# A change to a kernel

A Trainium2 kernel in raw Bass. Each change is traced through the code before it is run; then its result is given, and at the end why.

## The inputs

From the reference program:

~~~python
kernel_name = 'mk_adj_resnorm_d4_adj_r2_87b3a1'
~~~

The reference program's inputs, by name, type and shape:

~~~text
x: float32 [64, 128, 512]
adj: float32 [128, 128]
L0_gnn_bias: float32 [128]
L1_gnn_bias: float32 [512]
L2_gnn_W_lang: float32 [512, 512]
L2_gnn_W_grav: float32 [512, 512]
L2_gnn_W_V: float32 [512, 512]
L2_gnn_W_O: float32 [512, 512]
L2_gnn_gate_logit: float32 []
L2_gnn_log_sigma: float32 []
L3_gnn_bias: float32 [128]
~~~

## The kernel

This version passes the check below. Parts that the changes do not touch are left out, as marked.

~~~python
import concourse.bass as bass
from concourse import mybir
from contextlib import ExitStack, contextmanager
F32 = mybir.dt.float32
F16 = mybir.dt.float16
BF16 = mybir.dt.bfloat16
ALU = mybir.AluOpType
ACT = mybir.ActivationFunctionType
AX_X = mybir.AxisListType.X
ABSMAX = bass.bass_isa.ReduceOp.absmax
RMAX = bass.bass_isa.ReduceOp.max
B, P, N = 64, 128, 512
C = N // P
RUN, BAND = 16, 32
G = 4
NG = B // G
LATE = 2
# ... lines 18 to 25 left out
S_COL = 2.0 ** 15
S_W = 2.0 ** 13
S_AN = 2.0 ** 15
S_SQ = 2.0 ** 6
# ... lines 30 to 35 left out
 NSQ_MAX, SX, SAN, F_B, TMP_A, TMP_B, HALF, TMP_C, PLUS_HALF) = range(25)
NSCAL = 25
def need(eng, sem, value):
    if isinstance(value, int) and value <= 0:
        return
    eng.wait_ge(sem, value)
@contextmanager
def strided(eng, start, end, step):
    with eng.Fori(start // step, end // step) as u:
        yield u * step
def settle(eng, sem, value, idle):
    if isinstance(value, int):
        return need(eng, sem, value)
    eng.wait_ge(sem, value)
    eng.sem_inc(idle, 1)
class Step:
    def __init__(self, i, rem, total):
        self.i, self.rem, self.total = i, rem, total
# ... lines 54 to 59 left out
def pipeline(eng, total, depth, ring, step, ahead=0, special=0):
    head = -(-max(depth + ring, special) // ring) * ring
# ... lines 62 to 77 left out
class Chip:
    def __init__(self, nc, ctx):
        self.nc, self.ctx = nc, ctx
        self.n = 0
        self.taken = []
        self.X = self.sb(ctx, "x_all", [P, B, N])
        self.ident = self.sb(ctx, "ident", [P, P])
        self.ones = self.sb(ctx, "ones", [P, P])
        self.adj = self.sb(ctx, "adj", [P, P])
# ... lines 87 to 89 left out
        self.idle = {e: nc.alloc_semaphore(name=f"idle_{e}") for e in ("sp", "dve", "pool", "act")}
        self.rn_rows = nc.dram_tensor("rn_rows", (B, N), F32, kind="Internal").ap()
    def sb(self, ctx, name, shape, dt=F32):
        self.n += 1
        return ctx.enter_context(self.nc.sbuf_tensor(f"{name}_{self.n}", shape, dt))
    def ps(self, ctx, name, shape=(P, N), dt=F32):
        self.n += 1
        return ctx.enter_context(self.nc.psum_tensor(f"{name}_{self.n}", list(shape), dt))
    def sem(self, name):
        self.n += 1
        self.taken.append(self.nc.alloc_semaphore(name=f"{name}_{self.n}"))
        return self.taken[-1]
    def release_semaphores(self):
        self.nc.clear_and_free_semaphores(self.taken)
        self.taken = []
        self.nc.all_engine_barrier()
    def s(self, k):
        return self.sc[:, k:k + 1]
class Chain:
    def __init__(self, eng, sem):
        self.eng, self.sem, self.n = eng, sem, 0
    def __call__(self, ins):
        self.n += 1
        ins.then_inc(self.sem, 1)
        self.eng.wait_ge(self.sem, self.n)
def upper(d):
    return slice(d * P, N)
class ColumnScales:
    def __init__(self, k, rows_bank, scale, layer, early, tiles):
        self.k, self.scale = k, scale
# ... lines 120 to 131 left out
        self.chain, self.clamped, self.root_r, self.ready, self.stored, self.top = (k.sem(n) for n in (
            "rn_chain", "clamped", "root_ready", "rn_ready", "rn_stored", "nsq_top"))
    def clamp(self, dve):
        k = self.k
        k.nc.vector.tensor_scalar(self.d, self.src, 1.0 / self.scale, 1e-24, ALU.mult, ALU.max).then_inc(self.clamped, 1)
        dve.wait_ge(self.clamped, 1)
        k.nc.vector.tensor_reduce(k.sc[self.rows, NSQ_MAX:NSQ_MAX + 1], self.d, axis=AX_X, op=ALU.max).then_inc(self.top, 1)
    def take_root(self, act):
        act.wait_ge(self.clamped, 1)
        self.k.nc.scalar.activation(self.root, self.d, ACT.Sqrt).then_inc(self.root_r, 1)
    def invert(self, dve):
        dve.wait_ge(self.root_r, 1)
        self.k.nc.vector.reciprocal(self.rn, self.root).then_inc(self.chain, 1)
    def refine(self, dve):
        nc, d, root, rn = self.k.nc, self.d, self.root, self.rn
        dve.wait_ge(self.chain, 1)
        nc.vector.tensor_tensor(root, rn, rn, ALU.mult).then_inc(self.chain, 1)
        dve.wait_ge(self.chain, 2)
        nc.vector.scalar_tensor_tensor(root, d, -0.5 * S_RN, root, ALU.mult, ALU.mult).then_inc(self.chain, 1)
        dve.wait_ge(self.chain, 3)
        nc.vector.scalar_tensor_tensor(rn, root, 1.5 * S_RN, rn, ALU.add, ALU.mult).then_inc(self.ready, 1)
    def store(self, queue):
        queue.wait_ge(self.ready, 1)
        for rows, at in self.runs:
            queue.dma_start(self.k.rn_rows[at], rows).then_inc(self.stored, 16)
    def all_stored(self, eng):
        eng.wait_ge(self.stored, 16 * len(self.runs))
# ... lines 159 to 162 left out
class Operand:
    def __init__(self, k, mix, n, name, regions, sum_col):
        self.k, self.name, self.regions, self.sum_col = k, name, regions, sum_col
        self.scale_col, self.inverse_col = {"wl": (W_WL, M_WL), "wg": (W_WG, M_WG), "m": (W_M, M_M)}[name]
        self.hi, self.lo = mix.w[f"{name}_h"], mix.w[f"{name}_l"]
        self.part, self.q, self.half = mix.part[:, n, :], mix.fro[:, n:n + 1], mix.half[:, n:n + 1]
        self.prod, self.sq, self.sum, self.q_in, self.chain, self.scale_r, self.tmp_r, self.hi_r, self.lo_r = (
            k.sem(f"{name}_{n}") for n in ("product", "squares", "square_sum", "norm_in", "scale_chain", "scale_ready",
                                           "scaled", "hi", "lo"))
# ... lines 172 to 194 left out
        self.k.nc.scalar.activation(self.q, self.sum_col, ACT.Copy, scale=1.0 / (S_F * S_F)).then_inc(self.q_in, 1)
    def scales(self, pool):
# ... lines 197 to 205 left out
        scale = self.k.s(self.scale_col)
# ... lines 207 to 212 left out
    def scale_and_hi_on_vector(self, dve, buf):
        nc = self.k.nc
        dve.wait_ge(self.scale_r, 1)
        for d in range(C):
            for cs, src, scale in self.scaled_pieces(d):
                last = nc.vector.tensor_scalar(buf[:, d, cs], src, scale, None, ALU.mult)
            last.then_inc(self.tmp_r, 1)
        for d in range(C):
            dve.wait_ge(self.tmp_r, d + 1)
            nc.vector.tensor_copy(self.at(self.hi, d, self.cols(d)), buf[:, d, self.cols(d)]).then_inc(self.hi_r, 1)
    def lo_part(self, pool, buf):
        for d in range(C):
            pool.wait_ge(self.hi_r, d + 1)
            pool.tensor_tensor(self.at(self.lo, d, self.cols(d)), buf[:, d, self.cols(d)], self.at(self.hi, d, self.cols(d)),
                               ALU.subtract).then_inc(self.lo_r, 1)
# ... lines 228 to 233 left out
    def lo_direct(self, dve):
        for d in range(C):
            dve.wait_ge(self.hi_r, d + 1 if self.name == "m" else C)
            for cs, src, scale in self.scaled_pieces(d):
                self.k.nc.vector.scalar_tensor_tensor(self.at(self.lo, d, cs), src, scale, self.at(self.hi, d, cs), ALU.mult,
                                                      ALU.subtract).then_inc(self.lo_r, 1)
def packed(banks):
    return [banks[0][:, 0:N], banks[1][:, 0:N - P], banks[2][:, 0:N - 2 * P], banks[1][:, N - P:N]], banks[2][:, N - 1:N]
class MixWeights:
    def __init__(self, k, ctx, w, wl, wg, wv, wo):
        self.k, self.w = k, w
        self.a, self.b = (k.sb(ctx, n, [P, C, N]) for n in ("weights_a", "weights_b"))
        self.sources = {"wl": wl, "wg": wg, "wv": wv, "wo": wo}
        self.win = {}
        self.part = k.sb(ctx, "part_sq", [P, 3, C])
# ... lines 249 to 254 stand in the diff
        for h, half in enumerate(halves):
            sp.dma_start(half.rearrange("p (c n) -> p c n", c=C // 2),
                         self.sources["wv"][h * 2 * P:(h + 1) * 2 * P].rearrange("(c p) n -> p c n", p=P)
# ... lines 258 to 285 stand in the diff
                column = lambda t: t.rearrange("(p o) -> p o", o=1)
                single = lambda t: t.rearrange("(a b) -> a b", a=1).broadcast_to([P, 1])
                for q in range(PARTS):
                    sp.dma_start(k.X[:, per * q:per * (q + 1), :],
                                 x[per * q:per * (q + 1)].rearrange("b l n -> l b n")).then_inc(x_in[q], 16)
                    if q == 1:
                        mix.load(sp, "wl", mix.a)
                    if q == 0:
                        sp.dma_start(k.adj[:], adj).then_inc(small_in, 16)
                        sp.dma_start(k.bias0[:], column(b0)).then_inc(small_in, 16)
                        sp.dma_start(k.bias3[:], column(b3)).then_inc(small_in, 16)
                        sp.dma_start(k.s(GATE), single(gate)).then_inc(small_in, 16)
                        sp.dma_start(k.s(SIG), single(logsig)).then_inc(small_in, 16)
# ... lines 299 to 304 stand in the diff
                pool.wait_ge(zeroed, 1)
                pool.memset(unit_col[:, RUN - 1:RUN], 1.0).then_inc(consts, 1)
                pool.memset(k.ones[:], 1.0).then_inc(consts, 1)
# ... lines 308 to 310 left out
                pool.wait_ge(zeroed, 2)
                pool.affine_select(out=k.ident[:], in_=k.ident[:], compare_op=ALU.not_equal, fill=1.0, base=0,
                                   pattern=[[-1, P]], channel_multiplier=1).then_inc(consts, 1)
# ... lines 314 to 321 stand in the diff
                nc.scalar.activation(k.s(SIG), k.s(SIG), ACT.Exp, scale=-2.0)
                nc.scalar.activation(k.s(GATE), k.s(GATE), ACT.Exp, scale=-1.0)
                for q in range(PARTS):
                    if q == 6:
# ... lines 326 to 338 stand in the diff
                for b in range(B):
                    half, i = b // (2 * RUN), b % (2 * RUN) // 2
# ... lines 341 to 347 stand in the diff
                    if b == 7:
                        pe.wait_ge(mix.win["wl"], 16)
                    if b in (7, 11, 15, 19):
# ... lines 351 to 356 stand in the diff
                dve.wait_ge(small_in, 80)
                nc.vector.tensor_reduce(k.s(M_ADJ), k.adj[:], axis=AX_X, op=ALU.max,
                                        apply_absolute_value=True).then_inc(mx, 1)
                dve.wait_ge(mxall, 1)
                ch(nc.vector.tensor_scalar(k.s(M_ADJ), k.s(M_ADJ), 1e-18, 1.0 / S_W, ALU.max, ALU.mult))
                ch(nc.vector.reciprocal(k.s(W_ADJ), k.s(M_ADJ)))
                tokens.on_vector(k, dve, ch, w2_r)
                dve.wait_ge(sums, B // 2)
                early.clamp(dve)
# ... lines 366 to 516 stand in the diff
    ranks_set, copied, tr, simsum, dsum, open_r, masked, rounds, a_ready, ch_s, scale_r = (k.sem(n) for n in (
        "ranks_set", "copied", "transposed", "sim_sum", "diag_added", "open_columns", "masked", "rounds", "a_ready", "chain",
        "column_scale"))
    SIM = 1.0 / (S_RN * S_RN * B)
    st, sd_r, search, cnt_b, bad_in, bad_row, bad_seen, pick = (k.sem(n) for n in (
        "stats", "deviation", "search", "counts_b", "worst_rows", "worst_in_row", "worst_seen", "pick"))
    STEPS = 6
    MIDDLE = TOPK - 4
    HALF_C = C // 2
    with ExitStack() as ctx:
        raw, sim = ops.kept, ops.sim
# ... lines 528 to 544 left out
        with nc.Block() as block:
            @block.scalar
            def _(act):
                for i in range(C // 2):
                    nc.scalar.activation(raw[:, i, :], pair[i][:], ACT.Copy, scale=SIM).then_inc(copied, 1)
                if mix:
                    for c in range(C):
# ... lines 552 to 554 left out
                        nc.scalar.activation(mix.a[:, c, :], pair[c][:], ACT.Copy).then_inc(mix.woT_c, 1)
# ... lines 556 to 565 left out
                nc.scalar.activation(delta[:], mvs[:, :, 1], ACT.Sqrt).then_inc(sd_r, 1)
# ... lines 567 to 590 left out
            def _(pe):
                def worst_to_row():
                    pe.wait_ge(bad_in, 1)
                    nc.tensor.matmul(dr[0:1, P:2 * P], worst[:], k.ident[:], start=True, stop=True,
                                     skip_group_check=True).then_inc(bad_row, 1)
                def add_degrees(i):
                    pe.wait_ge(a_ready, i + 1)
                    for c in range(C):
                        nc.tensor.matmul(dr[:, c:c + 1], raw[:, i, c * P:(c + 1) * P], k.ones[:, 0:1],
                                         start=(i == 0 and c == 0), stop=(i == C - 1), skip_group_check=True)
# ... lines 601 to 603 left out
                for i in range(C):
                    need(pe, simsum, i - 1)
                    for j in range(C):
# ... lines 607 to 613 stand in the diff
                                                       k.ident[:])
                        last.then_inc(mix.woT_d, 1)
                    pe.wait_ge(mix.win["wg"], 16)
# ... lines 617 to 620 left out
                    pe.wait_ge(mix.win["wv"], 32)
# ... lines 622 to 629 left out
                    pe.wait_ge(mix.m.q_in, 1)
# ... lines 631 to 644 left out
            def _(pool):
# ... lines 646 to 652 left out
                for i in range(C):
                    pool.wait_ge(dsum, i + 1)
                    pool.affine_select(out=work[:, i, :], in_=sim[:, i, :], fill=SENT, **off_diagonal(i)).then_inc(open_r, 1)
# ... lines 656 to 664 left out
            def _(dve):
# ... lines 666 to 691 left out
                def search_step(it):
                    base = it * STEPS + 1
# ... lines 694 to 763 left out
        k.sem(n) for n in (
            "x_hi", "x_lo", "xw_done", "xw_hi", "xw_lo", "out_done", "out_biased", "added", "stats", "moments", "moments2",
            "rstd", "factor1", "shift2", "y_hi", "y_lo", "mix_done", "normed2"))
# ... lines 767 to 770 left out
    an_h, an_l, wa_h, wa_l, kept, sim, dr = ops.an_h, ops.an_l, ops.wa_h, ops.wa_l, ops.kept, ops.sim, ops.degrees
    with ExitStack() as ctx:
        xh, xl = (k.sb(ctx, n, [P, 2, N], F16) for n in ("xh", "xl"))
        wh, wl = (k.sb(ctx, n, [P, 2, N], F16) for n in ("xwh", "xwl"))
# ... lines 775 to 785 left out
        R, depth = 4, 10
        X = k.X
# ... lines 788 to 989 left out
def propagate(k, ops, bias, out, ahead):
# ... lines 991 to 997 left out
    an_h, an_l, wa_h, wa_l, kept, sim, dr = ops.an_h, ops.an_l, ops.wa_h, ops.wa_l, ops.kept, ops.sim, ops.degrees
    stored = [k.sem(f"stored{i}") for i in range(4)]
    with ExitStack() as ctx:
        xh, xl = (k.sb(ctx, n, [P, 2, N], F16) for n in ("xh", "xl"))
        wh, wl = (k.sb(ctx, n, [P, 2, N], F16) for n in ("xwh", "xwl"))
# ... lines 1003 to 1011 left out
        R, depth = 4, 7
        X = k.X
        H = ahead.COUNT + ahead.MORE
# ... lines 1015 to 1192 left out
    def __init__(self, k, ctx, homes=None):
        self.an_h, self.an_l = (k.sb(ctx, n, [P, C, N], F16) for n in ("an_h", "an_l"))
        self.wa_h, self.wa_l = (k.sb(ctx, n, [P, P], F16) for n in ("wa_h", "wa_l"))
        self.kept, self.sim = homes or (k.sb(ctx, n, [P, C, N]) for n in ("kept", "sim"))
        self.degrees = k.ps(ctx, "degrees")
class MixHead:
    def __init__(self, k, ctx):
        self.k = k
        self.xT = k.sb(ctx, "xT0", [P, 2, G, C, P], F16)
        self.tl = k.sb(ctx, "tl", [P, 2, C, N], F16)
        self.homes = (self.xT[:].rearrange("p h j d t -> p (h j d t)").bitcast(F32).rearrange("p (c n) -> p c n", c=C),
                      self.tl[:].rearrange("p h c n -> p (h c n)").bitcast(F32).rearrange("p (c n) -> p c n", c=C))
    def begin(self):
        self.hi_r, self.lo_r, self.landed = (self.k.sem(n) for n in ("head_hi", "head_lo", "head_transposed"))
    def take_hi(self, act, j):
        self.k.nc.scalar.activation(self.tl[:, 0, j, :], self.k.X[:, j, :], ACT.Copy, scale=S_LN).then_inc(self.hi_r, 1)
# ... lines 1209 to 1218 left out
class TokenWeights:
    def __init__(self, k, ctx, b1):
        self.b1 = b1
        self.w2 = k.sb(ctx, "w2", [P, P])
        self.w2h, self.w2l = (k.sb(ctx, n, [P, P], F16) for n in ("w2h", "w2l"))
        self.b1b = k.sb(ctx, "b1_bcast", [P, N])
        self.b1p = k.sb(ctx, "b1_parts", [P, N], BF16)
        self.take3 = k.sb(ctx, "take_parts", [P, P], BF16)
        self.eps = k.sb(ctx, "eps", [P, 2])
    def on_vector(self, k, dve, ch, done):
# ... lines 1229 to 1238 left out
    def on_pool(self, k, pool, weights, arrived):
# ... lines 1240 to 1244 left out
        for row in (0, 32, 64):
# ... lines 1246 to 1259 left out
class LastGroup:
    def __init__(self, k, ctx, ahead):
        self.k, self.first = k, B - G
# ... lines 1263 to 1266 left out
        self.sq = ahead.hi[:, 2 * G:4 * G].rearrange("p j n -> p (j n)").bitcast(F32)
        self.sq_hi, self.sq_lo = ahead.hi[:, 0:G], ahead.lo[:, 0:G]
        self.bn_r, self.mv_r, self.rs_r, self.ln_r, self.sq_r, self.hi_r, self.lo_r, self.sums, self.pick_r = (k.sem(n) for n in (
            "last_stats", "last_moments", "last_rstd", "last_normed", "last_squares", "last_sq_hi", "last_sq_lo",
            "last_sums", "last_pick"))
    def square(self, j):
        return self.sq[:, j * N:(j + 1) * N]
    def moments(self, dve, js):
        nc = self.k.nc
        for j in js:
            nc.vector.bn_stats(self.bn[:, j, :], self.k.X[:, self.first + j, :]).then_inc(self.bn_r, 1)
        for j in js:
            dve.wait_ge(self.bn_r, j + 1)
            nc.vector.bn_aggr(self.mv[:, j, :], self.bn[:, j, :]).then_inc(self.mv_r, 1)
    def scales(self, pool):
# ... lines 1282 to 1293 left out
    def normalise(self, act):
        act.wait_ge(self.rs_r, 4)
        for j in range(G):
            x = self.k.X[:, self.first + j, :]
            self.k.nc.scalar.activation(x, x, ACT.Identity, scale=self.rs[:, 0, j:j + 1],
                                        bias=self.rs[:, 1, j:j + 1]).then_inc(self.ln_r, 1)
    def squares(self, act, js):
        nc = self.k.nc
        for j in js:
            act.wait_ge(self.ln_r, j + 1)
            nc.scalar.activation(self.square(j), self.k.X[:, self.first + j, :], ACT.Square,
                                 scale=S_SQ ** 0.5).then_inc(self.sq_r, 1)
            act.wait_ge(self.sq_r, j + 1)
            nc.scalar.activation(self.sq_hi[:, j, :], self.square(j), ACT.Copy).then_inc(self.hi_r, 1)
    def low_parts(self, pool):
        for j in range(G):
            pool.wait_ge(self.hi_r, j + 1)
            pool.tensor_tensor(self.sq_lo[:, j, :], self.square(j), self.sq_hi[:, j, :], ALU.subtract).then_inc(self.lo_r, 1)
    def add_sums(self, pe, rows_bank):
# ... lines 1313 to 1319 left out
class EarlyProjections:
    COUNT, MORE = 16, 2
    def __init__(self, k, ctx):
        self.w = k.sb(ctx, "adj_scaled", [P, P])
        self.minus = k.sb(ctx, "minus_ident", [P, P], F16)
        self.hi, self.lo = (k.sb(ctx, n, [P, self.COUNT + self.MORE, N], F16) for n in ("early_xwh", "early_xwl"))
    def on_vector(self, k, ch):
        nc = k.nc
        ch(nc.vector.tensor_scalar(k.s(TMP_C), k.s(SX), k.s(W_ADJ), S_EVAC, ALU.mult, ALU.mult))
        ch(nc.vector.tensor_scalar(self.w[:], k.adj[:], k.s(TMP_C), None, ALU.mult))
        ch(nc.vector.tensor_scalar(self.minus[:], k.ident[:], -1.0, None, ALU.mult))
    def begin(self, k, first, banks):
        self.k = k
        self.projected, self.hi_r, self.less_hi, self.lo_r = (k.sem(n) for n in (
            "early_projected", "early_hi", "early_less_hi", "early_lo"))
        self.banks = [first] + [banks[(b - 1) % C] for b in range(1, self.COUNT)]
    def resume(self, k, banks):
        self.more_projected, self.more_hi, self.more_less, self.more_lo = (k.sem(n) for n in (
# ... lines 1338 to 1345 left out
    def subtract_more(self, pe, n):
        pe.wait_ge(self.more_hi, n + 1)
        self.k.nc.tensor.matmul(self.more_banks[n][:], self.minus[:], self.hi[:, self.COUNT + n, :], start=False, stop=True,
                                skip_group_check=True).then_inc(self.more_less, 1)
    def take_more(self, act, n):
        act.wait_ge(self.more_projected, n + 1)
        self.k.nc.scalar.activation(self.hi[:, self.COUNT + n, :], self.more_banks[n][:], ACT.Copy).then_inc(self.more_hi, 1)
        act.wait_ge(self.more_less, n + 1)
        self.k.nc.scalar.activation(self.lo[:, self.COUNT + n, :], self.more_banks[n][:], ACT.Copy).then_inc(self.more_lo, 1)
    def project(self, pe, b):
        need(pe, self.lo_r, b - C + 1)
        for c in range(C):
            cs = slice(c * P, (c + 1) * P)
            last = self.k.nc.tensor.matmul(self.banks[b][:, cs], self.k.X[:, b, cs], self.w[:], start=(c == 0), stop=False,
                                           skip_group_check=True)
        last.then_inc(self.projected, 1)
    def subtract(self, pe, b):
        pe.wait_ge(self.hi_r, b + 1)
        self.k.nc.tensor.matmul(self.banks[b][:], self.minus[:], self.hi[:, b, :], start=False, stop=True,
                                skip_group_check=True).then_inc(self.less_hi, 1)
    def take_hi(self, act, b):
        act.wait_ge(self.projected, b + 1)
        self.k.nc.scalar.activation(self.hi[:, b, :], self.banks[b][:], ACT.Copy).then_inc(self.hi_r, 1)
    def take_lo(self, act, b):
        act.wait_ge(self.less_hi, b + 1)
        self.k.nc.scalar.activation(self.lo[:, b, :], self.banks[b][:], ACT.Copy).then_inc(self.lo_r, 1)
# ... lines 1372 to 1381 stand in the diff
    (xs_hi, xs_lo, xt_in, tl_d, tl_h, tl_l, tg_d, tg_h, tg_l, gl_d, gg_d, tl_c, tg_c, diag_r, dd_r, bc_d, sum_r, mask_r, u_r, e_r,
     k_r, kt_in, kt_h, kt_l, v_d, v_h, v_l, o_d, o_u, bn_r, mv_r, rs_r, nm_r, ln_r, sq_r, sq_h, sq_l, ns_d, ksm, msk_r, consts,
     diag_pow, unit_ready, cleared) = (
        k.sem(n) for n in (
# ... lines 1386 to 1388 left out
            "out_added", "stats", "moments", "rstd", "shift", "normed", "sq_ready", "sq_hi", "sq_lo", "sums_done", "k_chain",
            "mask_ready", "constants", "length_pow", "unit_col_ready", "top_cleared"))
    with ExitStack() as ctx:
        xT = [head.xT, k.sb(ctx, "xT1", [P, 2, G, C, P], F16)]
        tg_hi, tg_lo, v_hi, v_lo = (k.sb(ctx, n, [P, C, N], F16) for n in ("tg_h", "tg_l", "v_h", "v_l"))
        tl_hi, tl_lo = head.tl[:, 0], head.tl[:, 1]
        kT = k.sb(ctx, "kT", [P, 2, G, P], F16)
        dd, gs, es = (k.sb(ctx, n, [P, N]) for n in ("dd", "gs", "es"))
        kernels = dd[:].bitcast(F16)
# ... lines 1398 to 1403 left out
        sq = k.sb(ctx, "sq", [P, N])
# ... lines 1405 to 1407 left out
        pick_r = k.sem("pick_ready")
# ... lines 1409 to 1417 left out
        tiles = xT[0][:].rearrange("p h j d t -> p (h j d t)").bitcast(F32)
        early = ColumnScales(k, rows_bank, S_SQ, 3, True, [tiles[:, i * N:(i + 1) * N] for i in range(3)])
        with nc.Block() as block:
# ... lines 1421 to 1439 left out
            def _(pe):
# ... lines 1441 to 1456 left out
                def gram(slot, bank, t_h, t_l, done):
# ... lines 1458 to 1466 left out
                def norm_sums(g):
# ... lines 1468 to 1471 left out
                    for part in range(2):
                        for j in range(G):
                            last = nc.tensor.matmul(rows_bank[j * BAND:(j + 1) * BAND, :], pick[:], (sq_hi, sq_lo)[part][:, j, :],
                                                    start=(isinstance(g, int) and g == 0 and part == 0), stop=False,
                                                    skip_group_check=True)
# ... lines 1477 to 1777 left out
def build(nc, x, adj, b0, b1, wl, wg, wv, wo, gate, logsig, b3, out):
    with ExitStack() as ctx:
        k = Chip(nc, ctx)
        with ExitStack() as parts:
            w = {f"{n}_{h}": k.sb(parts, f"{n}_{h}", [P, C, N] if n == "m" else [P, TRIANGLE], F16)
                 for n in ("wl", "wg", "m") for h in "hl"}
            head = MixHead(k, parts)
            with ExitStack() as layer:
                ops = GraphOperands(k, layer, head.homes)
                tokens = TokenWeights(k, layer, b1)
# ... lines 1788 to 1796 stand in the diff
            rows_bank = k.ps(ctx, "rows_bank")
            kernel_mix(k, w, rows_bank, head)
            k.release_semaphores()
# ... lines 1800 to 1806 stand in the diff
def kernel(**inputs):
    import numpy as _np
# ... lines 1809 to 1819 left out
    args.append(nc.dram_tensor("out_0_dram", (B, P, N), F32, kind="ExternalOutput").ap())
# ... lines 1821 to 1823 left out
~~~

## The check

Each version is built for the chip and then run in the instruction-level simulator with its race detector on. The run must end, and the outputs must be finite and agree with the reference within bounds. A version can fail by a data race, a semaphore race, a deadlock, NaN or inf, wrong values, a read of memory that it has not written, or a refusal by the build. The simulator fills memory that was never written with NaN and refuses most reads of bytes that still belong to an earlier tile.

## Change 1, to the kernel above

~~~diff
--- before.py
+++ after.py
@@ -249,6 +249,8 @@
         self.fro, self.half = (k.sb(ctx, n, [P, 3]) for n in ("squared_norm", "half_scale"))
     def load(self, sp, name, buf):
         sp.dma_start(buf[:], self.sources[name].rearrange("(c p) n -> p c n", p=P)).then_inc(self.win[name], 16)
+    def load_rows(self, sp, name, buf, c):
+        sp.dma_start(buf[:, c, :], self.sources[name][c * P:(c + 1) * P, :]).then_inc(self.win[name], 16)
     def load_value_weights(self, sp, ops):
         halves = [t[:].rearrange("p c n -> p (c n)").bitcast(F32) for t in (ops.an_h, ops.an_l)]
         self.value = [halves[c // 2][:, c % 2 * N:(c % 2 + 1) * N] for c in range(C)]
@@ -258,28 +260,129 @@
                          ).then_inc(self.win["wv"], 16)
     def arrive(self, *names):
         self.win = {n: self.k.sem(f"{n}_in") for n in names}
-    def during_load(self, ctx):
-        self.arrive("wl")
-        self.lang = Operand(self.k, self, 0, "wl", *packed([self.k.ps(ctx, f"u{i}") for i in range(3)]))
+    def during_load(self, banks):
+        self.arrive("wl", "wg", "wo", "wv")
+        self.lang = Operand(self.k, self, 0, "wl", *packed(banks[0:3]))
     def during_topk(self, pair, diag, spare, tp0, tp1):
         regions, _ = packed([diag, spare, tp1])
         self.grav = Operand(self.k, self, 1, "wg", regions, tp1[:, N - 1:N])
         self.m = Operand(self.k, self, 2, "m", [bank[:] for bank in pair], tp0[:, N - 1:N])
         self.woT_d, self.woT_c = self.k.sem("woT_done"), self.k.sem("woT_copied")
-def load_x(k, x, adj, b0, b3, gate, logsig, mix, rows_bank, tiles, tokens):
+class Similarity:
+    R = 4
+    def __init__(self, k, rows_bank, scale, layer, banks, buffers, late_tiles, shared):
+        self.k, self.layer, self.shared = k, layer, shared
+        self.pair, self.diag = banks
+        self.rnb, self.unit, self.hi, self.lo = buffers
+        self.late = ColumnScales(k, rows_bank, scale, layer, False, late_tiles)
+        self.split = B // 2 if layer == 0 else B - LATE * G
+        self.rn_in = [k.sem(f"rn_in{r}") for r in range(self.R)]
+        self.unit_ready, self.hi_ready, self.lo_even, self.lo_odd, self.gram_done = (k.sem(n) for n in (
+            "unit_ready", "hi_ready", "lo_even_ready", "lo_odd_ready", "gram_done"))
+        self.gmax_all, self.top_r, self.top_root, self.weights_r = (k.sem(n) for n in (
+            "gmax_all", "top_ready", "top_root", "weights_chain"))
+    def lo_of(self, r):
+        return self.lo_odd if r % 2 else self.lo_even
+    def lo_count(self, base, r):
+        return base // 2 + r // 2 + 1
+    def load(self, sp, base):
+        for r in range(self.R):
+            if not isinstance(base, int) or base > 0:
+                settle(sp, self.unit_ready, base + r - self.R + 1, self.k.idle["sp"])
+            row = base + r if self.layer == 0 else B - self.R - base + r
+            sp.dma_start(self.rnb[:, r, :], self.k.rn_rows[row].partition_broadcast(P)).then_inc(self.rn_in[r], 16)
+    def take_unit(self, dve, base, r, start=False):
+        b = base + r
+        dve.wait_ge(self.rn_in[r], (base // self.R + 1) * 16)
+        if not start:
+            dve.wait_ge(self.hi_ready, b - self.R + 1)
+            dve.wait_ge(self.lo_of(r), self.lo_count(base, r) - 2)
+        self.k.nc.vector.tensor_tensor(self.unit[:, r, :], self.k.X[:, b, :], self.rnb[:, r, :],
+                                       ALU.mult).then_inc(self.unit_ready, 1)
+    def lo_on_vector(self, dve, base, r, start=False):
+        b = base + r
+        dve.wait_ge(self.hi_ready, b + 1)
+        if not start:
+            dve.wait_ge(self.gram_done, b - self.R + 1)
+        self.k.nc.vector.tensor_tensor(self.lo[:, r, :], self.unit[:, r, :], self.hi[:, r, :],
+                                       ALU.subtract).then_inc(self.lo_of(r), 1)
+    def units(self, dve, base, start=False):
+        for r in range(self.R):
+            self.take_unit(dve, base, r, start)
+        for r in range(0, self.R, 2 if self.shared else 1):
+            self.lo_on_vector(dve, base, r, start)
+    def lo_on_pool(self, pool, base, start=False):
+        for r in range(1, self.R, 2):
+            b = base + r
+            if not start:
+                settle(pool, self.gram_done, b - self.R + 1, self.k.idle["pool"])
+            settle(pool, self.hi_ready, b + 1, self.k.idle["pool"])
+            pool.tensor_tensor(self.lo[:, r, :], self.unit[:, r, :], self.hi[:, r, :],
+                               ALU.subtract).then_inc(self.lo_of(r), 1)
+    def take_hi(self, act, base, r, start=False):
+        b = base + r
+        act.wait_ge(self.unit_ready, b + 1)
+        if not start:
+            act.wait_ge(self.gram_done, b - self.R + 1)
+        self.k.nc.scalar.activation(self.hi[:, r, :], self.unit[:, r, :], ACT.Copy).then_inc(self.hi_ready, 1)
+    def gram(self, pe, base, r, first=False, final=False):
+        nc, hi, lo, pair, diag = self.k.nc, self.hi, self.lo, self.pair, self.diag
+        pe.wait_ge(self.lo_of(r), self.lo_count(base, r))
+        pe.wait_ge(self.hi_ready, base + r + 1)
+        for i in range(C):
+            stat = hi[:, r, i * P:(i + 1) * P]
+            nc.tensor.matmul(pair[i][:], stat, lo[:, r, :], start=first, stop=False, skip_group_check=True)
+            if i < C - 1:
+                nc.tensor.matmul(pair[i][:, (i + 1) * P:], stat, hi[:, r, (i + 1) * P:], start=False,
+                                 stop=final, skip_group_check=True)
+            last = nc.tensor.matmul(diag[:, i * P:(i + 1) * P], stat, stat, start=(first and i == 0),
+                                    stop=final, skip_group_check=True)
+        last.then_inc(self.gram_done, 1)
+    def grams(self, pe, base, final=False):
+        for r in range(self.R):
+            self.gram(pe, base, r, False, final and r == self.R - 1)
+    def greatest(self, pool):
+        pool.wait_ge(self.late.top, 1)
+        pool.partition_all_reduce(self.k.s(NSQ_MAX), self.k.s(NSQ_MAX), P, RMAX).then_inc(self.gmax_all, 1)
+    def weights(self, dve, ops, ahead):
+        k, nc = self.k, self.k.nc
+        ch = Chain(dve, self.weights_r)
+        dve.wait_ge(self.gmax_all, 1)
+        nc.vector.tensor_scalar(k.s(TMP_A), k.s(NSQ_MAX), 1e-30, None, ALU.max).then_inc(self.top_r, 1)
+        ch(nc.vector.tensor_scalar(ops.wa_h[:], k.adj[:], k.s(W_ADJ), None, ALU.mult))
+        ch(nc.vector.scalar_tensor_tensor(ops.wa_l[:], k.adj[:], k.s(W_ADJ), ops.wa_h[:], ALU.mult, ALU.subtract))
+        dve.wait_ge(self.top_root, 1)
+        ch(nc.vector.reciprocal(k.s(TMP_A), k.s(TMP_B)))
+        ch(nc.vector.tensor_scalar(k.s(SX), k.s(TMP_A), S_COL, None, ALU.mult))
+        if ahead:
+            ahead.on_vector(k, ch)
+    def root_of_greatest(self, act):
+        act.wait_ge(self.top_r, 1)
+        self.k.nc.scalar.activation(self.k.s(TMP_B), self.k.s(TMP_A), ACT.Sqrt).then_inc(self.top_root, 1)
+def load_and_compare(k, ctx_out, x, adj, b0, b3, gate, logsig, mix, rows_bank, ops, tokens):
     nc = k.nc
-    PARTS, RS = 16, 4
+    PARTS, RS, R = 16, 4, Similarity.R
+    pair, diag = [k.ps(ctx_out, f"pair{i}") for i in range(C)], k.ps(ctx_out, "diag")
+    tiles = scratch_tiles(ops)
     x_in = [k.sem(f"x_in{q}") for q in range(PARTS)]
     small_in, consts, zeroed = k.sem("small_in"), k.sem("consts_set"), k.sem("ident_zeroed")
     mx, mxall, chain = k.sem("adj_max"), k.sem("adj_max_all"), k.sem("dve_chain")
     tokens.ident_r = consts
-    sq_ready, sums, b1_in, w2_r = k.sem("sq_ready"), k.sem("sums"), k.sem("b1_in"), k.sem("w2_ready")
+    sq_act, sq_pool, sums, b1_in, w2_r = (k.sem(n) for n in ("sq_on_act", "sq_on_pool", "sums", "b1_in", "w2_ready"))
     per = B // PARTS
+    SHARED = range(6, PARTS)
     with ExitStack() as ctx:
-        sq = k.sb(ctx, "sq", [P, RS, N])
+        sq = mix.b
         unit_col = k.sb(ctx, "unit_col", [P, RUN - 1 + BAND])
-        mix.during_load(ctx)
+        hi, lo = (k.sb(ctx, n, [P, R, N], F16) for n in ("unit_hi", "unit_lo"))
+        mix.during_load(pair)
         early = ColumnScales(k, rows_bank, 1.0, 0, True, tiles)
+        sim = Similarity(k, rows_bank, 1.0, 0, (pair, diag), (ops.sim, ops.kept, hi, lo), tiles, True)
+        def on_pool(b):
+            return b // per in SHARED and b % per == per - 1
+        def made(b):
+            n = sum(on_pool(i) for i in range(b + 1))
+            return (sq_pool, n) if on_pool(b) else (sq_act, b + 1 - n)
         with nc.Block() as block:
             @block.sync
             def _(sp):
@@ -299,6 +402,20 @@
                         sp.dma_start(tokens.b1b[:], tokens.b1.partition_broadcast(P)).then_inc(b1_in, 16)
                 early.store(sp)
                 early.all_stored(sp)
+                for base in range(0, B // 2, R):
+                    sim.load(sp, base)
+                    if base == 2 * R:
+                        sp.wait_ge(mix.lang.lo_r, C)
+                    if 2 * R <= base < 6 * R:
+                        mix.load_rows(sp, "wo", mix.a, base // R - 2)
+                sim.late.all_stored(sp)
+                mix.load_value_weights(sp, ops)
+                with strided(sp, B // 2, B // 2 + 4 * R, R) as base:
+                    sim.load(sp, base)
+                sp.wait_ge(sums, B)
+                mix.load(sp, "wg", mix.b)
+                with strided(sp, B // 2 + 4 * R, B, R) as base:
+                    sim.load(sp, base)
             @block.gpsimd
             def _(pool):
                 pool.memset(unit_col[:], 0.0).then_inc(zeroed, 1)
@@ -314,8 +431,21 @@
                 pool.wait_ge(mx, 1)
                 pool.partition_all_reduce(k.s(M_ADJ), k.s(M_ADJ), P, ABSMAX).then_inc(mxall, 1)
                 tokens.on_pool(k, pool, w2_r, b1_in)
-                mix.lang.scales(pool)
+                for b in range(B):
+                    if b == 9 * per:
+                        mix.lang.scales(pool)
+                    if on_pool(b):
+                        pool.wait_ge(x_in[b // per], 16)
+                        need(pool, sums, b - RS + 1)
+                        pool.tensor_tensor(sq[:, b % RS, :], k.X[:, b, :], k.X[:, b, :], ALU.mult).then_inc(sq_pool, 1)
                 mix.lang.lo_part(pool, mix.a)
+                for base in range(0, 3 * R, R):
+                    sim.lo_on_pool(pool, base, base == 0)
+                sim.late.store(pool)
+                with strided(pool, 3 * R, B, R) as base:
+                    sim.lo_on_pool(pool, base)
+                pool.wait_ge(early.top, 1)
+                sim.greatest(pool)
             @block.scalar
             def _(act):
                 act.wait_ge(small_in, 80)
@@ -326,13 +456,20 @@
                         mix.lang.square(act, mix.a)
                     if q == 8:
                         mix.lang.norm_out(act)
-                    if q == PARTS // 2 + 2:
+                    if q == PARTS // 2 + 1:
                         early.take_root(act)
                     act.wait_ge(x_in[q], 16)
-                    for i in range(per):
-                        b = q * per + i
-                        need(act, sums, b - RS + 1)
-                        nc.scalar.activation(sq[:, b % RS, :], k.X[:, b, :], ACT.Square).then_inc(sq_ready, 1)
+                    for b in range(q * per, (q + 1) * per):
+                        if not on_pool(b):
+                            need(act, sums, b - RS + 1)
+                            nc.scalar.activation(sq[:, b % RS, :], k.X[:, b, :], ACT.Square).then_inc(sq_act, 1)
+                for r in range(R):
+                    sim.take_hi(act, 0, r, True)
+                sim.late.take_root(act)
+                with strided(act, R, B, R) as base:
+                    for r in range(R):
+                        sim.take_hi(act, base, r)
+                sim.root_of_greatest(act)
             @block.tensor
             def _(pe):
                 pe.wait_ge(consts, 5)
@@ -341,7 +478,7 @@
                     j = 2 * half + b % 2
                     if b == B // 2:
                         pe.wait_ge(early.clamped, 1)
-                    pe.wait_ge(sq_ready, b + 1)
+                    pe.wait_ge(*made(b))
                     nc.tensor.matmul(rows_bank[j * BAND:(j + 1) * BAND, :], unit_col[:, RUN - 1 - i:RUN - 1 - i + BAND],
                                      sq[:, b % RS, :], start=(i == 0), stop=(i == RUN - 1),
                                      skip_group_check=True).then_inc(sums, 1)
@@ -351,6 +488,13 @@
                         mix.lang.multiply((b - 7) // 4, chunks(mix.a), chunks(mix.a))
                     if b == 27:
                         mix.lang.sum_squares(pe)
+                pe.wait_ge(mix.lang.tmp_r, C)
+                pe.wait_ge(mix.lang.q_in, 1)
+                for r in range(R):
+                    sim.gram(pe, 0, r, r == 0, False)
+                with strided(pe, R, B - R, R) as base:
+                    sim.grams(pe, base)
+                sim.grams(pe, B - R, True)
             @block.vector
             def _(dve):
                 ch = Chain(dve, chain)
@@ -366,151 +510,86 @@
                 early.invert(dve)
                 early.refine(dve)
                 mix.lang.scale_and_hi_on_vector(dve, mix.a)
-def similarity(k, ctx_out, rows_bank, scale, layer, mix, ops, ahead, last):
+                sim.units(dve, 0, True)
+                dve.wait_ge(sums, B)
+                sim.late.clamp(dve)
+                sim.units(dve, R)
+                sim.late.invert(dve)
+                sim.units(dve, 2 * R)
+                sim.late.refine(dve)
+                with strided(dve, 3 * R, B, R) as base:
+                    sim.units(dve, base)
+                sim.weights(dve, ops, None)
+    return pair, diag
+def similarity(k, ctx_out, rows_bank, scale, ops, ahead, last):
     nc = k.nc
-    if mix:
-        mix.arrive("wg", "wo", "wv")
-    pair = [k.ps(ctx_out, f"pair{i}") for i in range(C)]
-    diag = k.ps(ctx_out, "diag")
-    R = 4
-    gmax_all, top_r, top_root, weights_r = (k.sem(n) for n in ("gmax_all", "top_ready", "top_root", "weights_chain"))
-    late = ColumnScales(k, rows_bank, scale, layer, False, scratch_tiles(ops))
-    split = B // 2 if layer == 0 else B - LATE * G
-    rn_in = [k.sem(f"rn_in{r}") for r in range(R)]
-    unit_ready, hi_ready, lo_ready, gram_done = k.sem("unit_ready"), k.sem("hi_ready"), k.sem("lo_ready"), k.sem("gram_done")
+    R = Similarity.R
+    pair, diag = [k.ps(ctx_out, f"pair{i}") for i in range(C)], k.ps(ctx_out, "diag")
     with ExitStack() as ctx:
-        rnb, unit = ops.sim, ops.kept
-        hi = k.sb(ctx, "unit_hi", [P, R, N], F16)
-        lo = k.sb(ctx, "unit_lo", [P, R, N], F16)
+        hi, lo = (k.sb(ctx, n, [P, R, N], F16) for n in ("unit_hi", "unit_lo"))
+        sim = Similarity(k, rows_bank, scale, 3, (pair, diag), (ops.sim, ops.kept, hi, lo), scratch_tiles(ops), False)
+        lo_all = sim.lo_even
+        sim.lo_of = lambda r: lo_all
+        sim.lo_count = lambda base, r: base + r + 1
         with nc.Block() as block:
             @block.sync
             def _(sp):
-                def load(b, r):
-                    if not isinstance(b, int) or b >= R:
-                        settle(sp, unit_ready, b - R + 1, k.idle["sp"])
-                    row = b if layer == 0 else B - R - (b - r) + r
-                    sp.dma_start(rnb[:, r, :], k.rn_rows[row].partition_broadcast(P)).then_inc(rn_in[r], 16)
-                for r in range(R):
-                    load(r, r)
-                if mix:
-                    mix.load(sp, "wg", mix.b)
-                    mix.load(sp, "wo", mix.a)
-                with strided(sp, R, split, R) as base:
-                    for r in range(R):
-                        load(base + r, r)
-                late.all_stored(sp)
-                if mix:
-                    mix.load_value_weights(sp, ops)
-                with strided(sp, split, B, R) as base:
-                    for r in range(R):
-                        load(base + r, r)
+                sim.load(sp, 0)
+                with strided(sp, R, sim.split, R) as base:
+                    sim.load(sp, base)
+                sim.late.all_stored(sp)
+                with strided(sp, sim.split, B, R) as base:
+                    sim.load(sp, base)
             @block.gpsimd
             def _(pool):
-                if last:
-                    last.scales(pool)
-                    last.low_parts(pool)
-                late.store(pool)
-                pool.wait_ge(late.top, 1)
-                pool.partition_all_reduce(k.s(NSQ_MAX), k.s(NSQ_MAX), P, RMAX).then_inc(gmax_all, 1)
+                last.scales(pool)
+                last.low_parts(pool)
+                sim.late.store(pool)
+                sim.greatest(pool)
             @block.tensor
             def _(pe):
-                def gram(b, r, first, final):
-                    pe.wait_ge(lo_ready, b + 1)
-                    pe.wait_ge(hi_ready, b + 1)
-                    for i in range(C):
-                        stat = hi[:, r, i * P:(i + 1) * P]
-                        nc.tensor.matmul(pair[i][:], stat, lo[:, r, :], start=first, stop=False, skip_group_check=True)
-                        if i < C - 1:
-                            nc.tensor.matmul(pair[i][:, (i + 1) * P:], stat, hi[:, r, (i + 1) * P:], start=False,
-                                             stop=final, skip_group_check=True)
-                        last = nc.tensor.matmul(diag[:, i * P:(i + 1) * P], stat, stat, start=(first and i == 0),
-                                                stop=final, skip_group_check=True)
-                    last.then_inc(gram_done, 1)
                 for r in range(R):
-                    gram(r, r, r == 0, False)
-                head = R
-                if last:
-                    head = 5 * R
-                    for b in range(R, head):
-                        gram(b, b % R, False, False)
-                    last.add_sums(pe, rows_bank)
-                with strided(pe, head, B - R, R) as base:
-                    for r in range(R):
-                        gram(base + r, r, False, False)
-                for r in range(R):
-                    gram(B - R + r, r, False, r == R - 1)
+                    sim.gram(pe, 0, r, r == 0, False)
+                for base in range(R, 5 * R, R):
+                    sim.grams(pe, base)
+                last.add_sums(pe, rows_bank)
+                with strided(pe, 5 * R, B - R, R) as base:
+                    sim.grams(pe, base)
+                sim.grams(pe, B - R, True)
             @block.vector
             def _(dve):
-                def units(base, start):
-                    for r in range(R):
-                        b = base + r
-                        dve.wait_ge(rn_in[r], (b // R + 1) * 16 if isinstance(b, int) else (base // R + 1) * 16)
-                        if not start:
-                            dve.wait_ge(hi_ready, b - R + 1)
-                            dve.wait_ge(lo_ready, b - R + 1)
-                        nc.vector.tensor_tensor(unit[:, r, :], k.X[:, b, :], rnb[:, r, :], ALU.mult).then_inc(unit_ready, 1)
-                    for r in range(R):
-                        b = base + r
-                        dve.wait_ge(hi_ready, b + 1)
-                        if not start:
-                            dve.wait_ge(gram_done, b - R + 1)
-                        nc.vector.tensor_tensor(lo[:, r, :], unit[:, r, :], hi[:, r, :], ALU.subtract).then_inc(lo_ready, 1)
-                units(0, True)
-                head = R
-                if last:
-                    head = 6 * R
-                    last.moments(dve, range(0, 2))
-                    units(R, False)
-                    last.moments(dve, range(2, G))
-                    for base in range(2 * R, head, R):
-                        units(base, False)
-                    dve.wait_ge(last.sums, 1)
-                late.clamp(dve)
-                units(head, False)
-                late.invert(dve)
-                units(head + R, False)
-                late.refine(dve)
-                with strided(dve, head + 2 * R, B, R) as base:
-                    units(base, False)
-                ch = Chain(dve, weights_r)
-                dve.wait_ge(gmax_all, 1)
-                nc.vector.tensor_scalar(k.s(TMP_A), k.s(NSQ_MAX), 1e-30, None, ALU.max).then_inc(top_r, 1)
-                ch(nc.vector.tensor_scalar(ops.wa_h[:], k.adj[:], k.s(W_ADJ), None, ALU.mult))
-                ch(nc.vector.scalar_tensor_tensor(ops.wa_l[:], k.adj[:], k.s(W_ADJ), ops.wa_h[:], ALU.mult, ALU.subtract))
-                dve.wait_ge(top_root, 1)
-                ch(nc.vector.reciprocal(k.s(TMP_A), k.s(TMP_B)))
-                ch(nc.vector.tensor_scalar(k.s(SX), k.s(TMP_A), S_COL, None, ALU.mult))
-                if ahead:
-                    ahead.on_vector(k, ch)
+                sim.units(dve, 0, True)
+                last.moments(dve, range(0, 2))
+                sim.units(dve, R)
+                last.moments(dve, range(2, G))
+                for base in range(2 * R, 6 * R, R):
+                    sim.units(dve, base)
+                dve.wait_ge(last.sums, 1)
+                sim.late.clamp(dve)
+                sim.units(dve, 6 * R)
+                sim.late.invert(dve)
+                sim.units(dve, 7 * R)
+                sim.late.refine(dve)
+                with strided(dve, 8 * R, B, R) as base:
+                    sim.units(dve, base)
+                sim.weights(dve, ops, ahead)
             @block.scalar
             def _(act):
-                def split(b, r, start):
-                    act.wait_ge(unit_ready, b + 1)
-                    if not start:
-                        act.wait_ge(gram_done, b - R + 1)
-                    nc.scalar.activation(hi[:, r, :], unit[:, r, :], ACT.Copy).then_inc(hi_ready, 1)
-                for r in range(R):
-                    split(r, r, True)
-                head = R
-                if last:
-                    head = 6 * R
-                    for b in range(R, 3 * R):
-                        split(b, b % R, False)
-                    last.normalise(act)
-                    for b in range(3 * R, 4 * R):
-                        split(b, b % R, False)
-                    last.squares(act, range(0, 2))
-                    for b in range(4 * R, 4 * R + 2):
-                        split(b, b % R, False)
-                    last.squares(act, range(2, G))
-                    for b in range(4 * R + 2, head):
-                        split(b, b % R, False)
-                late.take_root(act)
-                with strided(act, head, B, R) as base:
+                def split(first, end):
+                    for b in range(first, end):
+                        sim.take_hi(act, b // R * R, b % R, b < R)
+                split(0, 3 * R)
+                last.normalise(act)
+                split(3 * R, 4 * R)
+                last.squares(act, range(0, 2))
+                split(4 * R, 4 * R + 2)
+                last.squares(act, range(2, G))
+                split(4 * R + 2, 6 * R)
+                sim.late.take_root(act)
+                with strided(act, 6 * R, B, R) as base:
                     for r in range(R):
-                        split(base + r, r, False)
-                act.wait_ge(top_r, 1)
-                nc.scalar.activation(k.s(TMP_B), k.s(TMP_A), ACT.Sqrt).then_inc(top_root, 1)
+                        sim.take_hi(act, base, r)
+                sim.root_of_greatest(act)
     return pair, diag
 def neighbours(k, pair, diag, spare, ops, mix, ahead):
     nc = k.nc
@@ -607,7 +686,7 @@
                         last = nc.tensor.transpose(tp[i % 2][:, j * P:(j + 1) * P], raw[:, j, i * P:(i + 1) * P], k.ident[:])
                     last.then_inc(tr, 1)
                 if mix:
-                    pe.wait_ge(mix.win["wo"], 16)
+                    pe.wait_ge(mix.win["wo"], 16 * C)
                     for c in range(C):
                         for r in range(C):
                             last = nc.tensor.transpose(pair[c][:, r * P:(r + 1) * P], mix.a[:, r, c * P:(c + 1) * P],
@@ -1372,10 +1451,6 @@
 def scratch_tiles(ops):
     h, l = (t[:].rearrange("p c n -> p (c n)").bitcast(F32) for t in (ops.an_h, ops.an_l))
     return h[:, 0:N], h[:, N:2 * N], l[:, 0:N]
-def select_neighbours(k, rows_bank, scale, layer, mix, ops, ahead=None, last=None):
-    with ExitStack() as banks:
-        pair, diag = similarity(k, banks, rows_bank, scale, layer, mix, ops, ahead, last)
-        neighbours(k, pair, diag, rows_bank, ops, mix, ahead)
 def kernel_mix(k, w, rows_bank, head):
     nc, X, idle = k.nc, k.X, k.idle["dve"]
     DIAG, SMALL = 5, 15
@@ -1788,9 +1863,9 @@
                 with ExitStack() as buffers:
                     mix = MixWeights(k, buffers, w, wl, wg, wv, wo)
                     rows_bank = k.ps(buffers, "rows_bank")
-                    load_x(k, x, adj, b0, b3, gate, logsig, mix, rows_bank, scratch_tiles(ops), tokens)
-                    k.release_semaphores()
-                    select_neighbours(k, rows_bank, 1.0, 0, mix, ops)
+                    with ExitStack() as banks:
+                        pair, diag = load_and_compare(k, banks, x, adj, b0, b3, gate, logsig, mix, rows_bank, ops, tokens)
+                        neighbours(k, pair, diag, rows_bank, ops, mix, None)
                     k.release_semaphores()
                 propagate_and_mix_tokens(k, ops, k.bias0, tokens, head)
                 k.release_semaphores()
@@ -1800,7 +1875,10 @@
         with ExitStack() as layer:
             ops = GraphOperands(k, layer)
             ahead = EarlyProjections(k, layer)
-            select_neighbours(k, rows_bank, S_SQ, 3, None, ops, ahead=ahead, last=LastGroup(k, layer, ahead))
+            last = LastGroup(k, layer, ahead)
+            with ExitStack() as banks:
+                pair, diag = similarity(k, banks, rows_bank, S_SQ, ops, ahead, last)
+                neighbours(k, pair, diag, rows_bank, ops, None, ahead)
             propagate(k, ops, k.bias3, out, ahead)
 _INS = ['x', 'adj', 'L0_gnn_bias', 'L1_gnn_bias', 'L2_gnn_W_lang', 'L2_gnn_W_grav', 'L2_gnn_W_V', 'L2_gnn_W_O',
         'L2_gnn_gate_logit', 'L2_gnn_log_sigma', 'L3_gnn_bias']
~~~

### Trace

1. Hunks in diff order.
- `MixWeights`: adds `load_rows` (one row block, +16 on `win[name]`); `during_load` now allocates the semaphores of all four weights and builds `lang` on `banks[0:3]`.
- A new class `Similarity` holds what were closures: `rn_in`, `unit_ready`, `hi_ready`, `lo_even`, `lo_odd`, `gram_done`, the `late` scales, and helpers per engine.
- `load_and_compare` merges loading with layer 0's similarity: `pair` and `diag` are allocated first, `sq = mix.b`, squares are split between ScalarE (`sq_act`) and GpSimd (`sq_pool`), and `wo` arrives in four pieces.
- `similarity` becomes the layer 3 version, with `lo_of` and `lo_count` overridden on the instance.
- `neighbours` waits `16 * C` for `wo`; `select_neighbours` disappears; `build` calls the pieces and drops one `release_semaphores`.

2. Squares. Question: can `made(b)` let PE read an unwritten slot? `SHARED = range(6, 16)`, `per = 4`, so `on_pool` holds for b = 27, 31, ..., 63. At b = 0 `made` gives (sq_act, 1). At b = 27, n = 1 gives (sq_pool, 1). At b = 28, (sq_act, 28), which is 29 squares less one. At b = 63, n = 10 gives (sq_pool, 10). Each semaphore has one producing engine. Both writers run `need(…, sums, b - RS + 1)`, so slot b % 4 is free. `sq` is `mix.b`, shape [P, 4, N], so indices 0 to 3 fit. It closes.

3. Do the loading streams block one another? ScalarE takes `early.take_root` at q = 9, needing `clamped`, which needs `sums` ≥ 32; of squares 0 to 31, ScalarE's own were issued by q = 7, and 27 and 31 are GpSimd's, issued in its own stream before `lang.scales`. PE waits `early.clamped` only at b = 32. GpSimd runs `lang.scales` before b = 36; the norm it needs comes from ScalarE at q = 8, after PE's `sum_squares` at b = 27. Square 27 needs only `sums` ≥ 24. DVE's `scale_and_hi_on_vector` follows `early.refine` and needs `scale_r`. No cycle appears in the printed lines.

4. `pair[0..2]` held the `lang` products; could grams overwrite them early? PE waits `pe.wait_ge(mix.lang.tmp_r, C)` and `pe.wait_ge(mix.lang.q_in, 1)`. The fourth `tmp_r` increment is on DVE's last scaled read, and `q_in` is on ScalarE's read of the sum column. `lo_part` reads `mix.a`, not PSUM. Both readers are covered.

5. Buffers reused by DMA. `wo` goes into `mix.a` after `sp.wait_ge(mix.lang.lo_r, C)`; GpSimd's last read of `buf` raises that, and each of those reads follows `hi_r`, DVE's copy from `buf`. `wg` goes into `mix.b` after `sums` ≥ 64, PE's last read of `sq`. `wv` goes into `an_h`/`an_l` after `late.all_stored`, which means the stores' full counts, themselves after `ready`. Early and late scales are given the same `tiles`, in layer 0 on different partitions; besides, `late.clamp` comes after `sim.units(dve, 0, True)`, whose `rn_in` loads SP issues only after `early.all_stored(sp)`. The reuse is ordered. Four pieces of 16 agree with the new wait of `16 * C`.

6. Layer 0's lo counts. Even slots raise `lo_even`, odd slots `lo_odd`, two each per base. `lo_count(base, r)` is base // 2 + r // 2 + 1. For base 4, r = 0: 3, minus 2 is 1, the lo of b = 0. For base 4, r = 2: 4 − 2 = 2, the lo of b = 2. For r = 3: 2 on `lo_odd`, from b = 3. Base 60, r = 3: 32 for the gram, 30 for the reuse. Subtracting 2 therefore means "one lap of the ring", because each parity counter advances by 2 per lap. Correct for layer 0.

7. Layer 0's steady state. SP's load at base 8 needs `unit_ready` 5 to 8, given by `units(dve, R)`, after `late.clamp` and `sums` ≥ 64. SP then waits `lo_r`, from GpSimd's `lo_part`, which precedes its `lo_on_pool`. GpSimd does bases 0, 4, 8 before `late.store`; DVE refines after base 8, so `ready` arrives. DVE at base 12 needs `lo_odd` ≥ 5 and 6, already raised at base 8. SP passes `late.all_stored` before loading row 32. GpSimd's reads across instructions are of other engines' data and are waited on. Layer 0 proceeds.

8. Layer 3's counts. The override is `lo_all = sim.lo_even`, `sim.lo_of = lambda r: lo_all`, `sim.lo_count = lambda base, r: base + r + 1`. The gram's wait is then lo ≥ b + 1, the same as the removed `pe.wait_ge(lo_ready, b + 1)`. But `take_unit` still says `self.lo_count(base, r) - 2`. The removed line was `dve.wait_ge(lo_ready, b - R + 1)`, that is b − 3. The new value is b + 1 − 2 = b − 1. With one counter a lap is 4, not 2. Is the stricter wait merely slower, or impossible?

9. By hand on DVE in layer 3, `shared` False:
- `sim.units(dve, 0, True)`: four `take_unit`s without ring waits, then four `lo_on_vector`s for r = 0, 1, 2, 3; the counter ends at 4.
- `last.moments(dve, range(0, 2))` does not touch it.
- `sim.units(dve, R)`, base 4: the first loop runs all `take_unit`s before any lo. r = 0 waits 4 + 0 + 1 − 2 = 3, met. r = 1 waits 4, met. r = 2 waits 5; the counter holds 4.
- The fifth increment is the lo of b = 4, issued by `lo_on_vector` in the second loop on the same DVE stream, after r = 2 and r = 3.

Could another engine raise it? Layer 3's gpsimd block runs only `last.scales`, `last.low_parts`, `late.store` and `greatest`; no `lo_on_pool`. Nothing else increments it, and a wait blocks its own in-order queue. DVE waits for itself for ever.

10. What follows. ScalarE's `take_hi` waits `unit_ready` ≥ 7 at b = 6, PE's gram 4 waits lo ≥ 5, and SP's load at base 8 waits `unit_ready` ≥ 7 for r = 2. All stall behind DVE.

11. Remaining places. Space: the [P, 4, N] fp32 square buffer goes and two fp16 [P, 4, N] tiles of equal total come, so there is no growth. PSUM gains nothing over the old similarity: `pair`, `diag`, `rows_bank`, `degrees`. The semaphores newly kept together number roughly 65 in the load phase plus about forty of the neighbours', under the 256 on the core, of which some are reserved. GpSimd's new operands are all in SBUF. `greatest` in layer 0 waits `early.top` too. `b // R * R` in `split` is on plain integers.

12. Weighing. No fault is found in layer 0's merged stage. The wait of 5 against a counter of 4 in layer 3 does not depend on timing and holds on every schedule. The forecast is a deadlock in the second similarity, at base 4, r = 2.

Verdict before the run: it deadlocks (chance of passing: 3 in 100).

### Result

The version deadlocked.

~~~text
DeadlockException: Deadlock detected!
simulate(): machine quiescent with 14 timeline(s) still parked — deadlock:
  Core 0: DVE waits for an instruction of its own.
  The program has branches, so an instruction said to be still to come may never run.
  Core 0: DVE is stuck at I-8696 (TensorTensor, kernel.py:300): lo_even_ready_339 (Sem125) is 4 and must be >= 5. DVE I-8703 (TensorTensor, kernel.py:307) would add 1, but comes 4 instructions after this wait, on the same engine; 31 more instructions would add to it.
  Core 0:
~~~

## Trying a fix

Steps 8 and 9 found this: DVE's stuck TensorTensor is `take_unit` at base 4, r = 2, with `lo_even_ready_339` at 4 against 5. The message is cut after that. The subtracted lap must be `self.R` for layer 3's single counter and 2 for the parity counters.

~~~diff
--- before.py
+++ after.py
@@ -297,5 +297,5 @@
         if not start:
             dve.wait_ge(self.hi_ready, b - self.R + 1)
-            dve.wait_ge(self.lo_of(r), self.lo_count(base, r) - 2)
+            dve.wait_ge(self.lo_of(r), self.lo_count(base, r) - (2 if self.shared else self.R))
         self.k.nc.vector.tensor_tensor(self.unit[:, r, :], self.k.X[:, b, :], self.rnb[:, r, :],
                                        ALU.mult).then_inc(self.unit_ready, 1)
~~~

Layer 3 now waits for base + r - 3, the removed code's count: at base 4 that is 1 to 4, all raised by `units(0)`. Each count still covers the lo that last read the unit slot. Layer 0 keeps its 2. `gram` uses `lo_count` unreduced and needs no change. The remaining risk is a race or wrong value later in layer 3 that the deadlock hid, but its engine order matches the removed closures, so a pass is likely. Chance of passing: 90 in 100.

The patched version ran through, but was refused by a rule of the check.

~~~text
negative_wait: it waits on a semaphore against a negative constant, or a register that may be negative, for which a chip waits for ever: leave such a wait out: ['DVE_tmp_1042']
loaded_wait: it waits on a semaphore against a value that is loaded from memory and that nothing bounds; a chip waits for ever on a negative one: load it with value_load(min_val=, max_val=), which asserts them, or wait against max(value, 0): ['DVE_tmp_1042']
~~~

### A second try, on top of the first

The first fault is gone: the version ran through, and a rule that the deadlock had hidden now refuses a DVE wait on `DVE_tmp_1042`. The message gives no line. Only layer 0 subtracts after a division: `base // 2 + r // 2 + 1 - 2` is `base // 2 - 1` for r = 0 and 1. It is at least 5 in the loop from `3 * R`, but likely the division loses that lower bound. The change brought this in; the removed wait was `b - R + 1`. The repair must subtract nothing after a division. `base // 2` does that: it counts every earlier lo of the parity, DVE's even ones being issued already and GpSimd's odd ones not needing the new unit. Layer 3 takes the removed form again, as `hi_ready` does.

~~~diff
--- before.py
+++ after.py
@@ -297,5 +297,5 @@
         if not start:
             dve.wait_ge(self.hi_ready, b - self.R + 1)
-            dve.wait_ge(self.lo_of(r), self.lo_count(base, r) - (2 if self.shared else self.R))
+            dve.wait_ge(self.lo_of(r), base // 2 if self.shared else b - self.R + 1)
         self.k.nc.vector.tensor_tensor(self.unit[:, r, :], self.k.X[:, b, :], self.rnb[:, r, :],
                                        ALU.mult).then_inc(self.unit_ready, 1)
~~~

Layer 0 waits for 2 at base 4 and 6 at base 12, which cover the slot's last lo. For r = 1 the wait now includes the previous base's r = 3 lo, which needs only its hi and an older gram, so no cycle arises. Uncounted increments come later on the same engine. A similar quotient, `base // self.R + 1`, was accepted. The risk is that the temporary belongs to another DVE wait. Chance of passing: 85 in 100.

The patched version passed the check.

The pass confirms both repairs: the deadlock is gone and the refused wait with it. It does not prove the guess about a lost lower bound, and the patched version was not run on a chip. In layer 0 the wait asks for more order than the slot needs: at r = 1 it includes GpSimd's r = 3 lo of the previous base. Layer 3 has its removed count back, the same values as after the first try. So the second try only quiets the check: the first had already ended the deadlock, and by the reading above the refused count was never negative. It was also not the only repair: against the second try's "must subtract nothing after a division", the message itself allows a wait against `max(value, 0)`.

## Why change 1 failed

Two rules decide the case, the first from the code and the second from the check. A wait cannot be met when every increment that it still lacks stands later on the same in-order engine. A wait must also not be made against a register that the check cannot show to be non-negative, even where the program's own values never go below zero.

Before the change `b - R + 1` kept both: it subtracted a whole ring in the counter's own units, and divided nothing.

A chip would be harmed by the first fault: the Trainium skill's PSUM page calls the VectorE queue strict FIFO, so the wait would hang there (not run). The second would likely do no harm there, since the quotient less one stays positive in this loop.

The trace in hindsight. The forecast of the deadlock was right, for the right cause. Step 8 decided it by asking what a lap is with one counter; step 9 counted the values to r = 2.

The message's "31 more instructions" agrees with the code: unrolled bases 4 to 28 give 28 increments and the loop body 4, so I-8703 and 31 others.

Step 6 checked the values of layer 0's counts, which hold, but not how the wait's register is formed; step 12 then found no fault in that stage. The second refusal lay there by the likeliest reading: the patched version changed layer 0's wait to a bare quotient and passed.

That pass also supports steps 2 to 7 on layer 0, for progress and for values. Step 3 on `lang.scales` and step 4 on what follows `q_in` rest partly on left-out lines. Step 11's semaphore counts are estimates; the build took them.

To carry over. When a helper's counter is overridden for a second caller, recompute every offset applied to it: a ring lap written as a bare constant must equal the increments per lap of that counter. Then check that the wait's increment is not later on the waiting engine, and that a count held in a register is plainly non-negative, above all where a constant is subtracted from a quotient.
